# A change to a kernel

A Trainium2 kernel in raw Bass for eight cores. Each change is traced through the code before it is run; then its result is given, and at the end why.

## The inputs

From the reference program:

~~~python
kernel_name = 'mk_seq_preln_d1_jaxref_1024_ff8b7b'
def setup_inputs(seed: int = 0):
    np.random.seed(seed)
    _w = jnp.asarray
    def _L0_attn_setup():
        import jax, jax.numpy as jnp
        import numpy as np
        D = 1024
        key = jax.random.key(seed)
        k0, k1, k2, k3 = jax.random.split(key, 4)
        x = jax.random.normal(k0, (4, 2048, D), dtype=jnp.float32)
        Wk = jax.random.normal(k1, (D, D), dtype=jnp.float32) * 0.02
        Wq = jax.random.normal(k2, (D, D), dtype=jnp.float32) * 0.02
        Wv = jax.random.normal(k3, (D, D), dtype=jnp.float32) * 0.02
        return {'x': x, 'Wk': Wk, 'Wq': Wq, 'Wv': Wv}
    _L0_attn_in = _L0_attn_setup()
    def _L0_ffn_setup():
        import jax, jax.numpy as jnp
        import numpy as np
        B, S, IN, OUT = (4, 8192, 1024, 1024)
        EPS = 1e-06
        def _xla_quantized_matmul(x2d, weight_q, weight_scale):
            amax = jnp.max(jnp.abs(x2d), axis=-1, keepdims=True)
            x_scale = jnp.maximum(amax, EPS) / 127.0
            x_q = jnp.clip(jnp.round(x2d / x_scale), -128, 127).astype(jnp.int8)
            acc = jax.lax.dot_general(x_q, weight_q, (((1,), (1,)), ((), ())), preferred_element_type=jnp.int32)
            return acc.astype(jnp.float32) * x_scale * weight_scale[None, :]
        key = jax.random.key(seed)
        k1, k2, k3, k4 = jax.random.split(key, 4)
        x = jax.random.normal(k1, (B, S, IN), dtype=jnp.float32)
        weight_q = jax.random.randint(k2, (OUT, IN), -128, 128, dtype=jnp.int32).astype(jnp.int8)
        weight_scale = jax.random.uniform(k3, (OUT,), dtype=jnp.float32, minval=0.001, maxval=0.01)
        bias = jax.random.normal(k4, (OUT,), dtype=jnp.float32) * 0.01
        return {'x': x, 'weight_q': weight_q, 'weight_scale': weight_scale, 'bias': bias}
    _L0_ffn_in = _L0_ffn_setup()
    _d = {
        "L0_attn_x": _L0_attn_in["x"],
        "L0_attn_Wk": _L0_attn_in["Wk"],
        "L0_attn_Wq": _L0_attn_in["Wq"],
        "L0_attn_Wv": _L0_attn_in["Wv"],
        "L0_ffn_weight_q": _L0_ffn_in["weight_q"],
        "L0_ffn_weight_scale": _L0_ffn_in["weight_scale"],
        "L0_ffn_bias": _L0_ffn_in["bias"],
    }
    _x0 = _d["L0_attn_x"]
    _d["L0_attn_x"] = jax.random.normal(jax.random.fold_in(jax.random.key(seed), 1), (8, 2048, 1024), dtype=_x0.dtype)
    del _x0
    return _d
~~~

## The kernel

This version passes the check below. Parts that the changes do not touch are left out, as marked.

~~~python
import numpy as np
import ml_dtypes
from contextlib import ExitStack
import concourse.bass as bass
import concourse.mybir as mybir
from concourse.bass_utils import run_bass_kernel_spmd
F32 = mybir.dt.float32
BF16 = mybir.dt.bfloat16
I8 = mybir.dt.int8
AF = mybir.ActivationFunctionType
ALU = mybir.AluOpType
AX = mybir.AxisListType
S, D = 2048, 1024
NT = S // 128
KC = D // 128
C_RND = 12582912.0
NEG_MASK = -1.0e30
LN_EPS = 1e-5
Q_EPS = 1e-6
NQB = 6
NV = 2 * NT
NM = 2 * KC
NQ = 2 * KC
NF = 2 * KC
FPT = 4
NX = 6
NT0 = 4
NTA = 6
ORDER = [t for z in range(NT // 2) for t in (NT - 1 - z, z)]
LAGA = 2
LAG = 4
LATE = NT - LAG - 1
NTP = NT - 2
SEMS = (
    "d_wqt", "d_wsb", "d_bb",
    "d_wv0", "d_wv1", "d_wv2", "d_wv3", "d_wv4", "d_wv5", "d_wv6", "d_wv7", "d_wq0", "d_wq1", "d_wq2", "d_wq3",
    "d_wk0", "d_wk1", "d_wk2", "d_wk3",
    "d_x0", "d_x1", "d_x2", "d_x3", "d_x4", "d_x5",
    "d_xr0", "d_xr1", "d_y0", "d_y1", "d_AT0", "d_AT1", "d_xqT0", "d_xqT1",
    "s_zero", "s_eps", "s_bn", "s_stat", "s_ln", "s_rstd", "s_xn",
    "s_trx", "s_xnT0", "s_xnT", "s_grp", "s_evV", "s_evW", "s_evF0", "s_evF",
    "s_sc", "s_max", "s_bias", "s_exp", "s_lsum", "s_linv",
    "s_av", "s_x1", "s_x1b",
    "s_bn2", "s_stat2", "s_negm2", "s_ln2", "s_rstd2", "s_nmr2", "s_xn1",
# ... lines 45 to 47 left out
def build_nc():
    nc = bass.Bass("TRN2", target_bir_lowering=False,
                   dynamic_dma_scratch_size=8192)
    x_h = nc.dram_tensor("x", [S, D], F32, kind="ExternalInput").ap()
    wqT_h = nc.dram_tensor("wqT", [D, D], F32, kind="ExternalInput").ap()
    wkT_h = nc.dram_tensor("wkT", [D, D], F32, kind="ExternalInput").ap()
    wv_h = nc.dram_tensor("wv", [D, D], F32, kind="ExternalInput").ap()
    wqt_h = nc.dram_tensor("wqt", [D, D], I8, kind="ExternalInput").ap()
    wsb_h = nc.dram_tensor("wsb", [128, D], F32, kind="ExternalInput").ap()
    bb_h = nc.dram_tensor("bb", [128, D], F32, kind="ExternalInput").ap()
    x0_h = nc.dram_tensor("x0", [128, 128 + D], F32, kind="ExternalInput").ap()
    y_h = nc.dram_tensor("y", [S, D], F32, kind="ExternalOutput").ap()
    off = [(nc.sbuf_base + 31) & ~31]
    def at(name, shape, dtype):
        nbytes = int(np.prod(shape[1:])) * mybir.dt.size(dtype)
        nbytes = (nbytes + 31) & ~31
        h = nc.alloc_sbuf_tensor_at(name, shape, dtype, offset=off[0])
        off[0] += nbytes
        return h
# ... lines 67 to 72 left out
    xnT = at("xnT", [128, KC * S], BF16)
    Vt = at("Vt", [128, NT * D], BF16)
    R = off[0]
    wqTs = at("wqT_sb", [128, KC * D], BF16)
    wkTs = at("wkT_sb", [128, KC * D], BF16)
    off[0] = R
    QT = at("QT", [128, KC * S], BF16)
    R = off[0]
    wvs = at("wv_sb", [128, KC * D], BF16)
    off[0] = R
    wqt = at("wqt_sb", [128, KC * D], BF16)
    Wm = at("Wm", [128, KC * D], BF16)
    zeros = Vt[:, NT * D - 128:NT * D]
    x0i = at("x0i", [128, 128 + D], F32)
    R = off[0] - 4 * D
    ident = x0i[:, 0:64].bitcast(BF16)
    mask = x0i[:, 64:128].bitcast(BF16)
    xbuf = [x0i[:, 128:128 + D]] + [at(f"xbuf{i}", [128, D], F32) for i in range(1, NX)]
    xnbuf = [at(f"xnbuf{i}", [128, D], BF16) for i in range(3)]
# ... lines 92 to 106 left out
    psBF = nc.alloc_psum_tensor("psBF", [128, 2048], BF16)
    psF1 = nc.alloc_psum_tensor("psF1", [128, 1024], F32)
    psF2 = nc.alloc_psum_tensor("psF2", [128, 1024], F32)
    psF3 = nc.alloc_psum_tensor("psF3", [128, 1024], F32)
    def psT(par):
        return psBF[:, par * 1024:(par + 1) * 1024]
    def psQ(b):
        t_ = (psF1, psF2, psF3)[b // 2]
        return t_[:, (b % 2) * 512:(b % 2 + 1) * 512]
    psS = (psF1, psF2)
    psMM = psF3
    psFF = psBF[:].bitcast(F32)
# ... lines 119 to 123 left out
    HALVES = [slice(0, 512), slice(512, 1024)]
    LAST = [slice(0, 512), slice(512, 768), slice(768, 1024)]
    def xn1_of(h):
        return xn1[:] if h < NT - 1 else A_sb[0][:].bitcast(F32)
    def xqf_of(h):
        return xqf[:] if h < NT - 1 else A_sb[1][:].bitcast(F32)
    def x1b_of(h):
        return x1b[h % 4] if h < NT - 1 else xr[(NT - 2) % 2]
    def t2_of(j):
        if j in (LATE + 1, NT - 1):
            return AT_sb[1][:].rearrange("p c r -> p (c r)").bitcast(F32)
        return xn1[:] if j == LATE + 2 else t2[:]
    def xqT_of(j):
        return AT_sb[0][:, 0:KC, :] if j == NTP - 1 else xqT[j % 2][:]
    groups = [("v", t, sl) for sl in range(2) for t in range(NT0)]
    groups += [("v", t, sl) for t in range(NT0, NT) for sl in range(2)]
    groups += [("m", ac, sl) for sl in range(2) for ac in range(KC)]
    groups += [("q", c, b4) for b4 in (3, 0, 2, 1) for c in range(KC)]
    def grp_dst(kind, c, b4):
        if kind == "v":
            return Vt[:, c * D + b4 * 512: c * D + (b4 + 1) * 512]
        if kind == "m":
            return Wm[:, c * D + b4 * 512: c * D + (b4 + 1) * 512]
        return QT[:, c * S + b4 * 512: c * S + (b4 + 1) * 512]
    def grp_ops(kind, c, b4, kc):
        if kind == "v":
            return (xnT[:, kc * S + c * 128: kc * S + (c + 1) * 128],
                    wvs[:, (b4 * KC + kc) * 512: (b4 * KC + kc + 1) * 512])
        if kind == "m":
            return (wqTs[:, kc * D + c * 128: kc * D + (c + 1) * 128],
                    wkTs[:, kc * D + b4 * 512: kc * D + (b4 + 1) * 512])
        return (Wm[:, kc * D + c * 128: kc * D + (c + 1) * 128],
                xnT[:, kc * S + b4 * 512: kc * S + (b4 + 1) * 512])
    def halves(i):
        nch = ORDER[i] + 1
        return [(lo, min(lo + 8, nch)) for lo in range(0, nch, 8)]
    def nhalf(i):
        return sum(len(halves(n)) for n in range(i + 1))
    def half_left(i, k):
        for n in range(i - 1, -1, -1):
            if len(halves(n)) > k:
                return nhalf(n - 1) + k + 1
        return 0
    def wide(i):
        return sum(len(halves(n)) == 2 for n in range(i + 1))
    with ExitStack() as ctx:
        e = ctx.enter_context
        sem = {s: e(nc.semaphore(s)) for s in SEMS}
        def wait(eng, name, n):
            if n > 0:
                eng.wait_ge(sem[name], n)
        def wait_x(eng, t):
            eng.wait_ge(sem[f"d_x{t % NX}"], 16 * (t // NX + 1))
        def sync_program(sy):
            sy.dma_start(x0i[:], x0_h).then_inc(sem["d_x0"], 16)
            for t in range(1, NT):
                if t in (4, 5):
                    sy.wait_ge(sem[f"d_wv{(4, 6)[t - 4]}"], 16)
                if t >= NX:
                    sy.wait_ge(sem["s_xn"], t - NX + 1)
                sy.dma_start(xbuf[t % NX][:], x_h[t * 128:(t + 1) * 128, :]).then_inc(
                    sem[f"d_x{t % NX}"], 16)
            sy.wait_ge(sem["d_wk3"], 16)
            sy.dma_start(wsb[:], wsb_h).then_inc(sem["d_wsb"], 16)
            sy.dma_start(bb[:], bb_h).then_inc(sem["d_bb"], 16)
            for it in range(NT + LAG + 1):
                i, r, m, j = it, it - 1, it - LAGA - 1, it - LAG - 1
                if 0 <= r < NT:
                    tr = ORDER[r]
                    if r >= 2:
                        sy.wait_ge(sem["s_x1"], 2 * (r - 1))
                    sy.dma_start(xr[r % 2][:], x_h[tr * 128:(tr + 1) * 128, :]).then_inc(
                        sem[f"d_xr{r % 2}"], 16)
                if 0 <= m < NTP:
                    sy.wait_ge(sem["s_rnd"], m + 1)
                    if m == NTP - 1:
                        sy.wait_ge(sem["s_av"], 2 * (NT - 1))
                    elif m >= 2:
                        sy.wait_ge(sem["s_ffn"], 2 * (m - 1))
                    sy.dma_start_transpose(xqT_of(m), xq[m % 2][:]).then_inc(
                        sem[f"d_xqT{m % 2}"], 16)
                if 0 <= j < NTP:
                    tj = ORDER[j]
                    if j <= LATE:
                        sy.wait_ge(sem["s_out"], j + 1)
                    else:
                        sy.wait_ge(sem["s_outh"], 2 * (j - LATE))
                    sy.dma_start(y_h[tj * 128:(tj + 1) * 128, :], outf[j % 2][:]).then_inc(
                        sem[f"d_y{j % 2}"], 16)
                if i < NT:
                    nch = ORDER[i] + 1
                    sy.wait_ge(sem["s_exp"], nhalf(i))
                    if i >= 2:
                        sy.wait_ge(sem["s_av"], 2 * (i - 1))
                    sy.dma_start_transpose(AT_sb[i % 2][:, 0:nch, :],
                                           A_sb[i % 2][:, 0:nch * 128]).then_inc(
                        sem[f"d_AT{i % 2}"], 16)
            j = NTP
            rows = slice(ORDER[j] * 128, (ORDER[j] + 1) * 128)
            sy.wait_ge(sem["s_outl"], 1)
            sy.dma_start(y_h[rows, HALVES[0]], t2_of(j)[:, HALVES[0]]).then_inc(sem["d_y0"], 16)
            sy.wait_ge(sem["s_outh"], 2 * (NTP - LATE) - 1)
            sy.dma_start(y_h[rows, HALVES[1]], t2_of(j)[:, HALVES[1]]).then_inc(sem["d_y0"], 16)
            j = NT - 1
            rows = slice(ORDER[j] * 128, (ORDER[j] + 1) * 128)
            for n, cols in enumerate(LAST):
                sy.wait_ge(sem["s_outl"], n + 2)
                sy.dma_start(y_h[rows, cols], t2_of(j)[:, cols]).then_inc(sem["d_y1"], 16)
            sy.wait_ge(sem["d_y0"], 16 * (NTP // 2 + 2))
            sy.wait_ge(sem["d_y1"], 16 * (NTP // 2 + len(LAST)))
        def gpsimd_program(g):
            def load_pair(w_sb, w_dram, p, name):
                g.dma_start(
                    w_sb[:, 2 * p * D:(2 * p + 2) * D].rearrange("p (c d) -> p c d", d=D),
                    w_dram[p * 256:(p + 1) * 256, :].rearrange("(c p) d -> p c d", p=128)
                ).then_inc(sem[name], 16)
            for p in range(8):
                g.dma_start(wvs[:, p * D:(p + 1) * D],
                            wv_h[p * 128:(p + 1) * 128, :]).then_inc(sem[f"d_wv{p}"], 16)
            wait_x(g, NT0 + 1)
            for p in range(4):
                load_pair(wqTs, wqT_h, p, f"d_wq{p}")
                load_pair(wkTs, wkT_h, p, f"d_wk{p}")
            g.wait_ge(sem["s_grp"], NV)
            g.dma_start(wqt[:].rearrange("p (c d) -> p c d", d=D),
                        wqt_h.rearrange("(c p) d -> p c d", p=128)).then_inc(sem["d_wqt"], 16)
            g.wait_ge(sem["d_bb"], 16)
            def add_bias(h):
                g.wait_ge(sem["s_x1"], 2 * (h + 1))
                if 4 <= h < NT - 1:
                    g.wait_ge(sem["s_out"], h - 3)
                g.tensor_add(x1b_of(h)[:], x1[h % 2][:], bb[:]).then_inc(sem["s_x1b"], 1)
            def add_out(j):
                g.wait_ge(sem["s_t2"], 2 * (j + 1))
                g.wait_ge(sem["s_x1b"], j + 1)
                if j >= 2:
                    g.wait_ge(sem[f"d_y{j % 2}"], 16 * (j // 2))
                g.tensor_add(outf[j % 2][:], t2_of(j), x1b_of(j)[:]).then_inc(sem["s_out"], 1)
            for i in range(LAGA, NT):
                add_bias(i - LAGA)
                if 0 <= i - LAG < LATE:
                    add_out(i - LAG)
            add_bias(NT - 2)
            add_bias(NT - 1)
            add_out(LATE)
            for j in range(LATE + 1, NTP):
                for sl in range(2):
                    g.wait_ge(sem["s_t2"], 2 * j + sl + 1)
                    g.wait_ge(sem["s_x1b"], j + 1)
                    g.wait_ge(sem[f"d_y{j % 2}"], 16 * (j // 2))
                    g.tensor_add(outf[j % 2][:, HALVES[sl]], t2_of(j)[:, HALVES[sl]],
                                 x1b_of(j)[:, HALVES[sl]]).then_inc(sem["s_outh"], 1)
            j = NTP
            g.wait_ge(sem["s_t2"], 2 * (j + 1))
            g.wait_ge(sem["s_x1b"], j + 1)
            g.tensor_add(t2_of(j)[:, HALVES[1]], t2_of(j)[:, HALVES[1]],
                         x1b_of(j)[:, HALVES[1]]).then_inc(sem["s_outh"], 1)
        def tensor_program(te):
            def transposes(t):
                te.wait_ge(sem["s_xn"], t + 1)
                wait(te, "s_xnT0", min(t - 1, NTA))
                wait(te, "s_xnT", t - 1 - NTA)
                for c in range(KC):
                    ins = te.transpose(psT(t % 2)[:, c * 128:(c + 1) * 128],
                                       xnbuf[t % 3][:, c * 128:(c + 1) * 128], ident)
                ins.then_inc(sem["s_trx"], 1)
            def bank_free(g):
                if g >= NQB:
                    if g - NQB < NV:
                        te.wait_ge(sem["s_evV"], g - NQB + 1)
                    else:
                        te.wait_ge(sem["s_evW"], g - NQB - NV + 1)
            def group(g):
                bank_free(g)
                for kc in range(KC):
                    lhsT, rhs = grp_ops(*groups[g], kc)
                    ins = te.matmul(psQ(g % NQB), lhsT, rhs, start=(kc == 0),
                                    stop=(kc == KC - 1))
                ins.then_inc(sem["s_grp"], 1)
            def six_groups(g0, names):
                for kc in range(KC):
                    if kc % 2 == 0:
                        for name in names:
                            te.wait_ge(sem[f"{name}{kc // 2}"], 16)
                    for g in range(g0, g0 + NQB):
                        if kc == 0:
                            bank_free(g)
                        lhsT, rhs = grp_ops(*groups[g], kc)
                        ins = te.matmul(psQ(g % NQB), lhsT, rhs, start=(kc == 0),
                                        stop=(kc == KC - 1))
                        if kc == KC - 1:
                            ins.then_inc(sem["s_grp"], 1)
            def idle_turns(n):
                for _ in range(n):
                    te.matmul(psQ(NQB - 1)[:, 0:128], zeros, zeros, start=True, stop=True)
            def first_values(sl, q, tiles):
                te.wait_ge(sem[f"d_wv{sl * 4 + q}"], 16)
                for t in tiles:
                    te.wait_ge(sem["s_xnT0"], t + 1)
                    g = sl * NT0 + t
                    if q == 0:
                        bank_free(g)
                    for kc in (2 * q, 2 * q + 1):
                        lhsT, rhs = grp_ops("v", t, sl, kc)
                        ins = te.matmul(psQ(g % NQB), lhsT, rhs, start=(kc == 0),
                                        stop=(kc == KC - 1))
                    if q == 3:
                        ins.then_inc(sem["s_grp"], 1)
            te.wait_ge(sem["s_zero"], 1)
            idle_turns(80)
            transposes(0)
            idle_turns(16)
            first_values(0, 0, (0,))
            idle_turns(12)
            transposes(1)
            idle_turns(15)
            first_values(0, 0, (1,))
            first_values(0, 1, (0, 1))
            idle_turns(4)
            transposes(2)
            first_values(0, 2, (0, 1))
            first_values(0, 3, (0, 1))
            for q in range(4):
                first_values(0, q, (2,))
            transposes(3)
            first_values(1, 0, (0, 1, 2))
            first_values(1, 1, (0, 1, 2))
            for q in range(4):
                first_values(0, q, (3,))
            first_values(1, 0, (3,))
            first_values(1, 1, (3,))
            first_values(1, 2, (0, 1, 2, 3))
            first_values(1, 3, (0, 1))
            transposes(4)
            first_values(1, 3, (2, 3))
            for t in range(NT0, NT):
                if t < NTA:
                    te.wait_ge(sem["s_xnT0"], t + 1)
                else:
                    te.wait_ge(sem["s_xnT"], t + 1 - NTA)
                group(2 * t)
                if t + 1 < NT:
                    transposes(t + 1)
                group(2 * t + 1)
            six_groups(NV, ["d_wq", "d_wk"])
            for g in range(NV + NQB, NV + NM):
                group(g)
            te.wait_ge(sem["s_evW"], NM // 2)
            for g in range(NV + NM, NV + NM + NQ):
                if g == NV + NM + KC // 2:
                    te.wait_ge(sem["s_evW"], NM)
                group(g)
            def late_queries(f):
                if 2 <= f < FPT + 2:
                    te.wait_ge(sem["s_evF0"], f - 1)
                elif f >= 2:
                    te.wait_ge(sem["s_evF"], f - 1 - FPT)
                for kc in range(KC):
                    lhsT, rhs = grp_ops(*groups[NV + NM + NQ + f], kc)
                    ins = te.matmul(psFF[:, (f % 2) * 512:(f % 2 + 1) * 512], lhsT, rhs,
                                    start=(kc == 0), stop=(kc == KC - 1))
                ins.then_inc(sem["s_grp"], 1)
            def scores(i):
                ti = ORDER[i]
                for k, (lo, hi) in enumerate(halves(i)):
                    if i == 0:
                        te.wait_ge(sem["s_evW"], NM + NQ - 2 + 2 * k)
                    wait(te, "s_exp", half_left(i, k))
                    nb = (hi - lo) * 128
                    for kc in range(KC):
# ... lines 394 to 434 left out
            def feed_forward_last(cols):
                te.wait_ge(sem["s_xqT"], 1)
                te.wait_ge(sem["s_xqTl"], 1)
                te.wait_ge(sem["s_t2"], 2 * (LATE + 2))
                for kc in range(KC):
                    ins = te.matmul(psFFN(NT - 1, cols), xqT_of(NT - 1)[:, kc, :],
                                    wqt[:, kc * D + cols.start: kc * D + cols.stop],
                                    start=(kc == 0), stop=(kc == KC - 1))
                ins.then_inc(sem["s_ffn"], 1)
# ... lines 444 to 459 left out
                    te.wait_ge(sem["s_evF"], NF - FPT)
# ... lines 461 to 476 left out
            for cols in LAST:
                feed_forward_last(cols)
        def vector_program(v):
            v.memset(zeros, 0.0).then_inc(sem["s_zero"], 1)
            v.memset(eps[:, 0:1], LN_EPS).then_inc(sem["s_eps"], 1)
            v.memset(eps[:, 2:3], C_RND).then_inc(sem["s_cst"], 1)
            v.memset(eps[:, 3:4], -C_RND).then_inc(sem["s_cst"], 1)
            def stats(t):
                stt = st1[t % 4]
                wait_x(v, t)
                for k in range(2):
                    v.bn_stats(stt[:, 6 * k:6 * k + 6],
                               xbuf[t % NX][:, k * 512:(k + 1) * 512]).then_inc(sem["s_bn"], 1)
                v.wait_ge(sem["s_bn"], 2 * t + 2)
                v.bn_aggr(stt[:, 12:14], stt[:, 0:12]).then_inc(sem["s_stat"], 1)
            def normalize(t):
                stt = st1[t % 4]
                v.wait_ge(sem["s_rstd"], t + 1)
                wait(v, "s_trx", t - 2)
                v.tensor_scalar(xnbuf[t % 3][:], xbuf[t % NX][:], stt[:, 12:13], stt[:, 17:18],
                                ALU.subtract, ALU.mult).then_inc(sem["s_xn"], 1)
            def copy_out(t):
                v.wait_ge(sem["s_trx"], t + 1)
                v.tensor_copy(
                    xnT[:].rearrange("p (c s) -> p c s", s=S)[:, :, t * 128:(t + 1) * 128],
                    psBF[:].rearrange("p (q c u) -> p q c u", q=2, u=128)[:, t % 2]
                ).then_inc(sem["s_xnT"], 1)
            for t in range(NT):
                stats(t)
                if t > NTA:
                    copy_out(t - 1)
                normalize(t)
            copy_out(NT - 1)
            for n, (kind, c, b4) in enumerate(groups[NV:NV + NM + NQ]):
                v.wait_ge(sem["s_grp"], NV + n + 1)
                v.tensor_copy(grp_dst(kind, c, b4), psQ((NV + n) % NQB)).then_inc(sem["s_evW"], 1)
            def row_max(i):
                stt = st3[i % 6]
                hv = halves(i)
                for k, (lo, hi) in enumerate(hv):
                    v.wait_ge(sem["s_sc"], nhalf(i - 1) + k + 1)
                    v.reduce_max(stt[:, k:k + 1], psS[k][:, 0:(hi - lo) * 128],
                                 axis=AX.X).then_inc(sem["s_max"], 1)
                v.wait_ge(sem["s_max"], nhalf(i))
                if len(hv) == 2:
                    v.tensor_scalar(stt[:, 2:3], stt[:, 0:1], stt[:, 1:2], -1.0 / 32.0,
                                    ALU.max, ALU.mult).then_inc(sem["s_bias"], 1)
                else:
                    v.tensor_scalar(stt[:, 2:3], stt[:, 0:1], -1.0 / 32.0, None,
                                    ALU.mult).then_inc(sem["s_bias"], 1)
# ... lines 527 to 589 left out
            def quant_scale(h):
                abs_max(h)
                scales(h)
# ... lines 593 to 602 left out
                v.tensor_add(t2_of(j)[:, cols], t2_of(j)[:, cols],
                             x1b_of(j)[:, cols]).then_inc(sem["s_outl"], 1)
            def copy_queries(f):
                v.wait_ge(sem["s_grp"], NV + NM + NQ + f + 1)
                v.tensor_copy(grp_dst(*groups[NV + NM + NQ + f]),
                              psFF[:, (f % 2) * 512:(f % 2 + 1) * 512]).then_inc(sem["s_evF0"], 1)
            for i in range(NT):
                h, m, j = i - LAGA, i - LAGA - 1, i - LAG
# ... lines 611 to 653 left out
        def scalar_program(s):
            s.wait_ge(sem["s_eps"], 1)
            s.activation(eps[:, 1:2], eps[:, 0:1], AF.Exp)
            def rstd(t):
                stt = st1[t % 4]
                s.wait_ge(sem["s_stat"], t + 1)
                s.activation(stt[:, 16:17], stt[:, 13:14], AF.Ln,
                             bias=eps[:, 0:1]).then_inc(sem["s_ln"], 1)
                s.wait_ge(sem["s_ln"], t + 1)
                s.activation(stt[:, 17:18], stt[:, 16:17], AF.Exp,
                             scale=-0.5).then_inc(sem["s_rstd"], 1)
            def copy_values(gs):
                for g in gs:
                    s.wait_ge(sem["s_grp"], g + 1)
                    s.copy(grp_dst(*groups[g]), psQ(g % NQB)).then_inc(sem["s_evV"], 1)
            def copy_out(t):
                s.wait_ge(sem["s_trx"], t + 1)
                s.copy(xnT[:].rearrange("p (c s) -> p c s", s=S)[:, :, t * 128:(t + 1) * 128],
                       psBF[:].rearrange("p (q c u) -> p q c u", q=2, u=128)[:, t % 2]
                       ).then_inc(sem["s_xnT0"], 1)
            for t in range(NT0):
                rstd(t)
                if t < NT0 - 1:
                    copy_out(t)
            copy_values((0, 1))
            copy_out(NT0 - 1)
            copy_values((2, 3))
            rstd(NT0)
            copy_values((4, 5))
            copy_out(NT0)
            rstd(NT0 + 1)
            copy_values((6, 7))
            copy_out(NT0 + 1)
            rstd(NT0 + 2)
            for t in range(NT0, NT):
                copy_values((2 * t, 2 * t + 1))
                if t + 3 < NT:
                    rstd(t + 3)
            def scale_rows(m):
                s.wait_ge(sem["s_inv"], m + 1)
                wait(s, "s_rnd", m)
                s.activation(xqf_of(m), xn1_of(m), AF.Identity,
                             scale=st3[m % 6][:, 28:29]).then_inc(sem["s_xqf"], 1)
            def scale_round(m):
# ... lines 698 to 700 left out
                if m == NT - 1:
                    s.wait_ge(sem["d_AT1"], 16 * (NT // 2))
                s.activation(xqf_of(m), xn1_of(m), AF.Identity, scale=st3[m % 6][:, 28:29],
                             bias=eps[:, 2:3]).then_inc(sem["s_xqf"], 1)
# ... lines 705 to 717 left out
            def normalize2(h):
# ... lines 719 to 730 left out
                if h < NT - 1:
                    wait(s, "s_xqf", h)
                else:
                    s.wait_ge(sem["d_AT0"], 16 * (NT // 2))
                s.activation(xn1_of(h), x1[h % 2][:], AF.Identity, scale=hst[:, 24:25],
                             bias=hst[:, 25:26]).then_inc(sem["s_xn1"], 1)
            def copy_queries(f):
                s.wait_ge(sem["s_grp"], NV + NM + NQ + f + 1)
                s.copy(grp_dst(*groups[NV + NM + NQ + f]),
                       psFF[:, (f % 2) * 512:(f % 2 + 1) * 512]).then_inc(sem["s_evF"], 1)
            for i in range(NT):
                h, m = i - LAGA, i - LAGA - 1
# ... lines 743 to 768 left out
_NC_CACHE = None
def _get_nc():
    global _NC_CACHE
    if _NC_CACHE is None:
        _NC_CACHE = build_nc()
    return _NC_CACHE
def kernel(L0_attn_x, L0_attn_Wk, L0_attn_Wq, L0_attn_Wv,
           L0_ffn_weight_q, L0_ffn_weight_scale, L0_ffn_bias):
    x = np.ascontiguousarray(np.asarray(L0_attn_x, dtype=np.float32))
    wkT = np.ascontiguousarray(np.asarray(L0_attn_Wk, dtype=np.float32).T)
    wqT = np.ascontiguousarray(np.asarray(L0_attn_Wq, dtype=np.float32).T)
    wv = np.ascontiguousarray(np.asarray(L0_attn_Wv, dtype=np.float32).reshape(
        4, 2, 128, 2, 512).transpose(3, 0, 2, 1, 4).reshape(D, D))
    wqt = np.ascontiguousarray(np.asarray(L0_ffn_weight_q).T)
    wsb = np.ascontiguousarray(np.broadcast_to(
        np.asarray(L0_ffn_weight_scale, dtype=np.float32)[None, :], (128, D)))
    bb = np.ascontiguousarray(np.broadcast_to(
        np.asarray(L0_ffn_bias, dtype=np.float32)[None, :], (128, D)))
    r = np.arange(128)
    mask = np.where(r[:, None] >= r[None, :], 0.0, NEG_MASK).astype(ml_dtypes.bfloat16)
    ident = np.eye(128).astype(ml_dtypes.bfloat16)
    idm = np.ascontiguousarray(np.concatenate([ident, mask], axis=1)).view(np.float32)
    nc = _get_nc()
    in_maps = [dict(x=x[b], x0=np.ascontiguousarray(np.concatenate([idm, x[b, 0:128]], axis=1)),
                    wqT=wqT, wkT=wkT, wv=wv, wqt=wqt,
                    wsb=wsb, bb=bb) for b in range(8)]
    res = run_bass_kernel_spmd(nc, in_maps, core_ids=list(range(8)))
    out = np.stack([np.asarray(res.results[b]["y"]) for b in range(8)], axis=0)
    return out.astype(np.float32)
~~~

## The check

Each version is built for the chip and then run in the instruction-level simulator with its race detector on. The run must end, and the outputs must be finite and agree with the reference within bounds. A version can fail by a data race, a semaphore race, a deadlock, NaN or inf, wrong values, a read of memory that it has not written, or a refusal by the build. The simulator fills memory that was never written with NaN and refuses most reads of bytes that still belong to an earlier tile.

## Change 1, to the kernel above

~~~diff
--- before.py
+++ after.py
@@ -21,11 +21,13 @@
 NV = 2 * NT
 NM = 2 * KC
 NQ = 2 * KC
+NMQ = NM + KC
+NQ3 = NMQ + NV - 4
+NG = NM + NV + NQ
 NF = 2 * KC
 FPT = 4
 NX = 6
 NT0 = 4
-NTA = 6
 ORDER = [t for z in range(NT // 2) for t in (NT - 1 - z, z)]
 LAGA = 2
 LAG = 4
@@ -33,12 +35,13 @@
 NTP = NT - 2
 SEMS = (
     "d_wqt", "d_wsb", "d_bb",
-    "d_wv0", "d_wv1", "d_wv2", "d_wv3", "d_wv4", "d_wv5", "d_wv6", "d_wv7", "d_wq0", "d_wq1", "d_wq2", "d_wq3",
-    "d_wk0", "d_wk1", "d_wk2", "d_wk3",
+    "d_wl0", "d_wl1", "d_wl2", "d_wl3", "d_wl4", "d_wl5", "d_wl6", "d_wl7",
+    "d_wr0", "d_wr1", "d_wr2", "d_wr3",
+    "d_wv0", "d_wv1", "d_wv2", "d_wv3", "d_wv4", "d_wv5", "d_wv6", "d_wv7",
     "d_x0", "d_x1", "d_x2", "d_x3", "d_x4", "d_x5",
-    "d_xr0", "d_xr1", "d_y0", "d_y1", "d_AT0", "d_AT1", "d_xqT0", "d_xqT1",
+    "d_xT0", "d_xT1", "d_xT2", "d_xr0", "d_xr1", "d_y0", "d_y1", "d_AT0", "d_AT1", "d_xqT0", "d_xqT1",
     "s_zero", "s_eps", "s_bn", "s_stat", "s_ln", "s_rstd", "s_xn",
-    "s_trx", "s_xnT0", "s_xnT", "s_grp", "s_evV", "s_evW", "s_evF0", "s_evF",
+    "s_wq", "s_wk", "s_trx", "s_xnTa", "s_xnTd", "s_grp", "s_eva", "s_evd", "s_evF0", "s_evF",
     "s_sc", "s_max", "s_bias", "s_exp", "s_lsum", "s_linv",
     "s_av", "s_x1", "s_x1b",
     "s_bn2", "s_stat2", "s_negm2", "s_ln2", "s_rstd2", "s_nmr2", "s_xn1",
@@ -49,8 +52,8 @@
     nc = bass.Bass("TRN2", target_bir_lowering=False,
                    dynamic_dma_scratch_size=8192)
     x_h = nc.dram_tensor("x", [S, D], F32, kind="ExternalInput").ap()
-    wqT_h = nc.dram_tensor("wqT", [D, D], F32, kind="ExternalInput").ap()
-    wkT_h = nc.dram_tensor("wkT", [D, D], F32, kind="ExternalInput").ap()
+    wl_h = nc.dram_tensor("wl", [D, D + 512], F32, kind="ExternalInput").ap()
+    wr_h = nc.dram_tensor("wr", [D // 2, D], F32, kind="ExternalInput").ap()
     wv_h = nc.dram_tensor("wv", [D, D], F32, kind="ExternalInput").ap()
     wqt_h = nc.dram_tensor("wqt", [D, D], I8, kind="ExternalInput").ap()
     wsb_h = nc.dram_tensor("wsb", [128, D], F32, kind="ExternalInput").ap()
@@ -82,7 +85,12 @@
     off[0] = R
     wqt = at("wqt_sb", [128, KC * D], BF16)
     Wm = at("Wm", [128, KC * D], BF16)
-    zeros = Vt[:, NT * D - 128:NT * D]
+    zeros = at("zeros", [128, 128], BF16)
+    WL = D + 512
+    wlf = [Vt[:].bitcast(F32)[:, p * WL:(p + 1) * WL] for p in range(5)]
+    wlf += [xnT[:].bitcast(F32)[:, p * WL:(p + 1) * WL] for p in range(3)]
+    wrf = [xnT[:].bitcast(F32)[:, 3 * WL + p * D:3 * WL + (p + 1) * D] for p in range(3)]
+    wrf += [wvs[:].bitcast(F32)[:, 0:D]]
     x0i = at("x0i", [128, 128 + D], F32)
     R = off[0] - 4 * D
     ident = x0i[:, 0:64].bitcast(BF16)
@@ -110,9 +118,11 @@
     psF3 = nc.alloc_psum_tensor("psF3", [128, 1024], F32)
     def psT(par):
         return psBF[:, par * 1024:(par + 1) * 1024]
-    def psQ(b):
-        t_ = (psF1, psF2, psF3)[b // 2]
-        return t_[:, (b % 2) * 512:(b % 2 + 1) * 512]
+    def psG(g):
+        b = g if g in (6, 7) else (g + 2) % 6 if g < 6 else g % 6
+        if b >= 6:
+            return psBF[:].bitcast(F32)[:, (b - 6) * 512:(b - 5) * 512]
+        return (psF1, psF2, psF3)[b // 2][:, (b % 2) * 512:(b % 2 + 1) * 512]
     psS = (psF1, psF2)
     psMM = psF3
     psFF = psBF[:].bitcast(F32)
@@ -135,10 +145,17 @@
         return xn1[:] if j == LATE + 2 else t2[:]
     def xqT_of(j):
         return AT_sb[0][:, 0:KC, :] if j == NTP - 1 else xqT[j % 2][:]
-    groups = [("v", t, sl) for sl in range(2) for t in range(NT0)]
-    groups += [("v", t, sl) for t in range(NT0, NT) for sl in range(2)]
-    groups += [("m", ac, sl) for sl in range(2) for ac in range(KC)]
-    groups += [("q", c, b4) for b4 in (3, 0, 2, 1) for c in range(KC)]
+    groups = [("m", ac, sl) for sl in range(2) for ac in range(KC)]
+    groups += [("q", c, 0) for c in range(KC)]
+    groups += [("v", t, sl) for t in range(NT - 2) for sl in range(2)]
+    groups += [("q", c, 3) for c in range(KC)]
+    groups += [("v", t, sl) for t in range(NT - 2, NT) for sl in range(2)]
+    groups += [("q", c, b4) for b4 in (2, 1) for c in range(KC)]
+    by_act = [groups[g][0] == "v" or g < KC and g % 2 == 0 or KC <= g < NM for g in range(NG)]
+    def values(t):
+        return NMQ + 2 * t + (KC if t >= NT - 2 else 0)
+    def nev(g):
+        return sum(a == by_act[g] for a in by_act[:g + 1])
     def grp_dst(kind, c, b4):
         if kind == "v":
             return Vt[:, c * D + b4 * 512: c * D + (b4 + 1) * 512]
@@ -174,16 +191,35 @@
                 eng.wait_ge(sem[name], n)
         def wait_x(eng, t):
             eng.wait_ge(sem[f"d_x{t % NX}"], 16 * (t // NX + 1))
+        def n_xT(t):
+            return len(range(t, NT0 - 1, -3))
+        def wait_copied(eng, g):
+            eng.wait_ge(sem["s_eva" if by_act[g] else "s_evd"], nev(g))
         def sync_program(sy):
-            sy.dma_start(x0i[:], x0_h).then_inc(sem["d_x0"], 16)
-            for t in range(1, NT):
-                if t in (4, 5):
-                    sy.wait_ge(sem[f"d_wv{(4, 6)[t - 4]}"], 16)
+            def load_rows(t):
                 if t >= NX:
                     sy.wait_ge(sem["s_xn"], t - NX + 1)
                 sy.dma_start(xbuf[t % NX][:], x_h[t * 128:(t + 1) * 128, :]).then_inc(
                     sem[f"d_x{t % NX}"], 16)
-            sy.wait_ge(sem["d_wk3"], 16)
+            for p in range(8):
+                sy.dma_start(wlf[p], wl_h[p * 128:(p + 1) * 128, :]).then_inc(
+                    sem[f"d_wl{p}"], 16)
+            for p in range(4):
+                sy.dma_start(wrf[p], wr_h[p * 128:(p + 1) * 128, :]).then_inc(
+                    sem[f"d_wr{p}"], 16)
+            sy.dma_start(x0i[:], x0_h).then_inc(sem["d_x0"], 16)
+            for t in range(1, NT0):
+                load_rows(t)
+            sy.wait_ge(sem["d_wv5"], 16)
+            load_rows(NT0)
+            load_rows(NT0 + 1)
+            for t in range(NT0, NT):
+                if t + 2 < NT:
+                    load_rows(t + 2)
+                sy.wait_ge(sem["s_xn"], t + 1)
+                sy.dma_start_transpose(
+                    xnT[:].rearrange("p (c s) -> p c s", s=S)[:, :, t * 128:(t + 1) * 128],
+                    xnbuf[t % 3][:]).then_inc(sem[f"d_xT{t % 3}"], 16)
             sy.dma_start(wsb[:], wsb_h).then_inc(sem["d_wsb"], 16)
             sy.dma_start(bb[:], bb_h).then_inc(sem["d_bb"], 16)
             for it in range(NT + LAG + 1):
@@ -232,19 +268,12 @@
             sy.wait_ge(sem["d_y0"], 16 * (NTP // 2 + 2))
             sy.wait_ge(sem["d_y1"], 16 * (NTP // 2 + len(LAST)))
         def gpsimd_program(g):
-            def load_pair(w_sb, w_dram, p, name):
-                g.dma_start(
-                    w_sb[:, 2 * p * D:(2 * p + 2) * D].rearrange("p (c d) -> p c d", d=D),
-                    w_dram[p * 256:(p + 1) * 256, :].rearrange("(c p) d -> p c d", p=128)
-                ).then_inc(sem[name], 16)
+            wait_x(g, 1)
+            g.wait_ge(sem["s_wk"], 12)
             for p in range(8):
                 g.dma_start(wvs[:, p * D:(p + 1) * D],
                             wv_h[p * 128:(p + 1) * 128, :]).then_inc(sem[f"d_wv{p}"], 16)
-            wait_x(g, NT0 + 1)
-            for p in range(4):
-                load_pair(wqTs, wqT_h, p, f"d_wq{p}")
-                load_pair(wkTs, wkT_h, p, f"d_wk{p}")
-            g.wait_ge(sem["s_grp"], NV)
+            g.wait_ge(sem["s_grp"], NG)
             g.dma_start(wqt[:].rearrange("p (c d) -> p c d", d=D),
                         wqt_h.rearrange("(c p) d -> p c d", p=128)).then_inc(sem["d_wqt"], 16)
             g.wait_ge(sem["d_bb"], 16)
@@ -281,105 +310,72 @@
         def tensor_program(te):
             def transposes(t):
                 te.wait_ge(sem["s_xn"], t + 1)
-                wait(te, "s_xnT0", min(t - 1, NTA))
-                wait(te, "s_xnT", t - 1 - NTA)
+                if t < 2:
+                    wait_copied(te, 6 + t)
+                else:
+                    te.wait_ge(sem["s_xnTa"], t - 1)
                 for c in range(KC):
                     ins = te.transpose(psT(t % 2)[:, c * 128:(c + 1) * 128],
                                        xnbuf[t % 3][:, c * 128:(c + 1) * 128], ident)
                 ins.then_inc(sem["s_trx"], 1)
-            def bank_free(g):
-                if g >= NQB:
-                    if g - NQB < NV:
-                        te.wait_ge(sem["s_evV"], g - NQB + 1)
-                    else:
-                        te.wait_ge(sem["s_evW"], g - NQB - NV + 1)
+            def chunks(g, kcs):
+                for kc in kcs:
+                    lhsT, rhs = grp_ops(*groups[g], kc)
+                    ins = te.matmul(psG(g), lhsT, rhs, start=(kc == 0), stop=(kc == KC - 1))
+                if kcs[-1] == KC - 1:
+                    ins.then_inc(sem["s_grp"], 1)
             def group(g):
-                bank_free(g)
-                for kc in range(KC):
-                    lhsT, rhs = grp_ops(*groups[g], kc)
-                    ins = te.matmul(psQ(g % NQB), lhsT, rhs, start=(kc == 0),
-                                    stop=(kc == KC - 1))
-                ins.then_inc(sem["s_grp"], 1)
-            def six_groups(g0, names):
-                for kc in range(KC):
-                    if kc % 2 == 0:
-                        for name in names:
-                            te.wait_ge(sem[f"{name}{kc // 2}"], 16)
-                    for g in range(g0, g0 + NQB):
-                        if kc == 0:
-                            bank_free(g)
-                        lhsT, rhs = grp_ops(*groups[g], kc)
-                        ins = te.matmul(psQ(g % NQB), lhsT, rhs, start=(kc == 0),
-                                        stop=(kc == KC - 1))
-                        if kc == KC - 1:
-                            ins.then_inc(sem["s_grp"], 1)
+                wait_copied(te, g - 6)
+                chunks(g, range(KC))
             def idle_turns(n):
                 for _ in range(n):
-                    te.matmul(psQ(NQB - 1)[:, 0:128], zeros, zeros, start=True, stop=True)
-            def first_values(sl, q, tiles):
-                te.wait_ge(sem[f"d_wv{sl * 4 + q}"], 16)
-                for t in tiles:
-                    te.wait_ge(sem["s_xnT0"], t + 1)
-                    g = sl * NT0 + t
-                    if q == 0:
-                        bank_free(g)
-                    for kc in (2 * q, 2 * q + 1):
-                        lhsT, rhs = grp_ops("v", t, sl, kc)
-                        ins = te.matmul(psQ(g % NQB), lhsT, rhs, start=(kc == 0),
-                                        stop=(kc == KC - 1))
-                    if q == 3:
-                        ins.then_inc(sem["s_grp"], 1)
+                    te.matmul(psG(3)[:, 0:128], zeros[:], zeros[:], start=True, stop=True)
             te.wait_ge(sem["s_zero"], 1)
-            idle_turns(80)
+            idle_turns(70)
+            for kc in range(KC):
+                te.wait_ge(sem["s_wq"], kc + 1)
+                te.wait_ge(sem["s_wk"], kc + 1)
+                for g in range(KC):
+                    chunks(g, (kc,))
+            for kcs in ((0, 1), (2, 3), (4, 5, 6, 7)):
+                te.wait_ge(sem["s_wk"], KC + kcs[-1] // 2 + 1)
+                for g in range(KC, KC + NQB):
+                    if kcs[0] == 0:
+                        wait_copied(te, g - KC)
+                    chunks(g, kcs)
             transposes(0)
-            idle_turns(16)
-            first_values(0, 0, (0,))
-            idle_turns(12)
+            group(NM - 2)
             transposes(1)
-            idle_turns(15)
-            first_values(0, 0, (1,))
-            first_values(0, 1, (0, 1))
-            idle_turns(4)
+            group(NM - 1)
             transposes(2)
-            first_values(0, 2, (0, 1))
-            first_values(0, 3, (0, 1))
-            for q in range(4):
-                first_values(0, q, (2,))
             transposes(3)
-            first_values(1, 0, (0, 1, 2))
-            first_values(1, 1, (0, 1, 2))
-            for q in range(4):
-                first_values(0, q, (3,))
-            first_values(1, 0, (3,))
-            first_values(1, 1, (3,))
-            first_values(1, 2, (0, 1, 2, 3))
-            first_values(1, 3, (0, 1))
-            transposes(4)
-            first_values(1, 3, (2, 3))
-            for t in range(NT0, NT):
-                if t < NTA:
-                    te.wait_ge(sem["s_xnT0"], t + 1)
-                else:
-                    te.wait_ge(sem["s_xnT"], t + 1 - NTA)
-                group(2 * t)
-                if t + 1 < NT:
-                    transposes(t + 1)
-                group(2 * t + 1)
-            six_groups(NV, ["d_wq", "d_wk"])
-            for g in range(NV + NQB, NV + NM):
-                group(g)
-            te.wait_ge(sem["s_evW"], NM // 2)
-            for g in range(NV + NM, NV + NM + NQ):
-                if g == NV + NM + KC // 2:
-                    te.wait_ge(sem["s_evW"], NM)
-                group(g)
+            te.wait_ge(sem["s_xnTa"], 3)
+            te.wait_ge(sem["s_xnTd"], 1)
+            for c in range(KC):
+                if c in (0, KC // 2):
+                    wait_copied(te, KC - 1 if c == 0 else NM - 1)
+                    wait_copied(te, KC - 2 if c == 0 else NM - 1)
+                group(NM + c)
+            for t in range(NT):
+                if t >= NT0:
+                    te.wait_ge(sem[f"d_xT{t % 3}"], 16 * n_xT(t))
+                for sl in range(2):
+                    if t == 0:
+                        for p in range(4 * sl, 4 * sl + 4):
+                            te.wait_ge(sem[f"d_wv{p}"], 16)
+                    group(values(t) + sl)
+                if t == NT - 3:
+                    for u in (NT - 2, NT - 1):
+                        te.wait_ge(sem[f"d_xT{u % 3}"], 16 * n_xT(u))
+                    for c in range(KC):
+                        group(NQ3 + c)
             def late_queries(f):
                 if 2 <= f < FPT + 2:
                     te.wait_ge(sem["s_evF0"], f - 1)
                 elif f >= 2:
                     te.wait_ge(sem["s_evF"], f - 1 - FPT)
                 for kc in range(KC):
-                    lhsT, rhs = grp_ops(*groups[NV + NM + NQ + f], kc)
+                    lhsT, rhs = grp_ops(*groups[NG + f], kc)
                     ins = te.matmul(psFF[:, (f % 2) * 512:(f % 2 + 1) * 512], lhsT, rhs,
                                     start=(kc == 0), stop=(kc == KC - 1))
                 ins.then_inc(sem["s_grp"], 1)
@@ -387,7 +383,8 @@
                 ti = ORDER[i]
                 for k, (lo, hi) in enumerate(halves(i)):
                     if i == 0:
-                        te.wait_ge(sem["s_evW"], NM + NQ - 2 + 2 * k)
+                        wait_copied(te, NG - 3 + 2 * k)
+                        wait_copied(te, NQ3 + KC - 1)
                     wait(te, "s_exp", half_left(i, k))
                     nb = (hi - lo) * 128
                     for kc in range(KC):
@@ -477,7 +474,7 @@
             for cols in LAST:
                 feed_forward_last(cols)
         def vector_program(v):
-            v.memset(zeros, 0.0).then_inc(sem["s_zero"], 1)
+            v.memset(zeros[:], 0.0).then_inc(sem["s_zero"], 1)
             v.memset(eps[:, 0:1], LN_EPS).then_inc(sem["s_eps"], 1)
             v.memset(eps[:, 2:3], C_RND).then_inc(sem["s_cst"], 1)
             v.memset(eps[:, 3:4], -C_RND).then_inc(sem["s_cst"], 1)
@@ -492,24 +489,48 @@
             def normalize(t):
                 stt = st1[t % 4]
                 v.wait_ge(sem["s_rstd"], t + 1)
-                wait(v, "s_trx", t - 2)
+                if t - 3 < NT0:
+                    wait(v, "s_trx", t - 2)
+                else:
+                    v.wait_ge(sem[f"d_xT{t % 3}"], 16 * n_xT(t - 3))
                 v.tensor_scalar(xnbuf[t % 3][:], xbuf[t % NX][:], stt[:, 12:13], stt[:, 17:18],
                                 ALU.subtract, ALU.mult).then_inc(sem["s_xn"], 1)
-            def copy_out(t):
-                v.wait_ge(sem["s_trx"], t + 1)
+            def copy_groups(gs):
+                for g in gs:
+                    v.wait_ge(sem["s_grp"], g + 1)
+                    v.tensor_copy(grp_dst(*groups[g]), psG(g)).then_inc(sem["s_evd"], 1)
+            def cast_left(p):
+                v.wait_ge(sem[f"d_wl{p}"], 16)
+                v.tensor_copy(wkTs[:, p * D:p * D + 512], wlf[p][:, D:]).then_inc(
+                    sem["s_wk"], 1)
+            def cast_right(p):
+                v.wait_ge(sem[f"d_wr{p}"], 16)
                 v.tensor_copy(
-                    xnT[:].rearrange("p (c s) -> p c s", s=S)[:, :, t * 128:(t + 1) * 128],
-                    psBF[:].rearrange("p (q c u) -> p q c u", q=2, u=128)[:, t % 2]
-                ).then_inc(sem["s_xnT"], 1)
-            for t in range(NT):
-                stats(t)
-                if t > NTA:
-                    copy_out(t - 1)
+                    wkTs[:].rearrange("p (c d) -> p c d", d=D)[:, 2 * p:2 * p + 2, 512:],
+                    wrf[p].rearrange("p (c d) -> p c d", d=512)).then_inc(sem["s_wk"], 1)
+            for p in range(8):
+                cast_left(p)
+            cast_right(0)
+            copy_groups((1, 3, 5, 7))
+            for p in range(1, 4):
+                cast_right(p)
+            stats(0)
+            for t in range(NT0):
+                if t + 1 < NT0:
+                    stats(t + 1)
                 normalize(t)
-            copy_out(NT - 1)
-            for n, (kind, c, b4) in enumerate(groups[NV:NV + NM + NQ]):
-                v.wait_ge(sem["s_grp"], NV + n + 1)
-                v.tensor_copy(grp_dst(kind, c, b4), psQ((NV + n) % NQB)).then_inc(sem["s_evW"], 1)
+            v.wait_ge(sem["s_trx"], NT0)
+            v.tensor_copy(
+                xnT[:].rearrange("p (c s) -> p c s", s=S)[:, :, (NT0 - 1) * 128:NT0 * 128],
+                psBF[:].rearrange("p (q c u) -> p q c u", q=2, u=128)[:, (NT0 - 1) % 2]
+            ).then_inc(sem["s_xnTd"], 1)
+            copy_groups(range(NM, NMQ))
+            stats(NT0)
+            for t in range(NT0, NT):
+                if t + 1 < NT:
+                    stats(t + 1)
+                normalize(t)
+            copy_groups(range(NQ3, NQ3 + KC))
             def row_max(i):
                 stt = st3[i % 6]
                 hv = halves(i)
@@ -603,8 +624,8 @@
                 v.tensor_add(t2_of(j)[:, cols], t2_of(j)[:, cols],
                              x1b_of(j)[:, cols]).then_inc(sem["s_outl"], 1)
             def copy_queries(f):
-                v.wait_ge(sem["s_grp"], NV + NM + NQ + f + 1)
-                v.tensor_copy(grp_dst(*groups[NV + NM + NQ + f]),
+                v.wait_ge(sem["s_grp"], NG + f + 1)
+                v.tensor_copy(grp_dst(*groups[NG + f]),
                               psFF[:, (f % 2) * 512:(f % 2 + 1) * 512]).then_inc(sem["s_evF0"], 1)
             for i in range(NT):
                 h, m, j = i - LAGA, i - LAGA - 1, i - LAG
@@ -662,33 +683,39 @@
                 s.wait_ge(sem["s_ln"], t + 1)
                 s.activation(stt[:, 17:18], stt[:, 16:17], AF.Exp,
                              scale=-0.5).then_inc(sem["s_rstd"], 1)
-            def copy_values(gs):
+            def cast_rows(p):
+                s.wait_ge(sem[f"d_wl{p}"], 16)
+                s.copy(wqTs[:, p * D:(p + 1) * D], wlf[p][:, 0:D]).then_inc(sem["s_wq"], 1)
+            def copy_groups(gs):
                 for g in gs:
                     s.wait_ge(sem["s_grp"], g + 1)
-                    s.copy(grp_dst(*groups[g]), psQ(g % NQB)).then_inc(sem["s_evV"], 1)
+                    s.copy(grp_dst(*groups[g]), psG(g)).then_inc(sem["s_eva"], 1)
             def copy_out(t):
                 s.wait_ge(sem["s_trx"], t + 1)
                 s.copy(xnT[:].rearrange("p (c s) -> p c s", s=S)[:, :, t * 128:(t + 1) * 128],
                        psBF[:].rearrange("p (q c u) -> p q c u", q=2, u=128)[:, t % 2]
-                       ).then_inc(sem["s_xnT0"], 1)
-            for t in range(NT0):
-                rstd(t)
-                if t < NT0 - 1:
-                    copy_out(t)
-            copy_values((0, 1))
-            copy_out(NT0 - 1)
-            copy_values((2, 3))
+                       ).then_inc(sem["s_xnTa"], 1)
+            for p in range(8):
+                cast_rows(p)
+            copy_groups((0, 2, 4, 6, 8, 9))
+            rstd(0)
+            copy_groups((10,))
+            rstd(1)
+            copy_groups((11, 12))
+            rstd(2)
+            copy_groups((13,))
+            copy_out(0)
+            rstd(3)
+            copy_groups((14,))
+            copy_out(1)
+            copy_groups((15,))
+            copy_out(2)
             rstd(NT0)
-            copy_values((4, 5))
-            copy_out(NT0)
             rstd(NT0 + 1)
-            copy_values((6, 7))
-            copy_out(NT0 + 1)
-            rstd(NT0 + 2)
-            for t in range(NT0, NT):
-                copy_values((2 * t, 2 * t + 1))
-                if t + 3 < NT:
-                    rstd(t + 3)
+            for t in range(NT):
+                copy_groups((values(t), values(t) + 1))
+                if t + NT0 + 2 < NT:
+                    rstd(t + NT0 + 2)
             def scale_rows(m):
                 s.wait_ge(sem["s_inv"], m + 1)
                 wait(s, "s_rnd", m)
@@ -735,8 +762,8 @@
                 s.activation(xn1_of(h), x1[h % 2][:], AF.Identity, scale=hst[:, 24:25],
                              bias=hst[:, 25:26]).then_inc(sem["s_xn1"], 1)
             def copy_queries(f):
-                s.wait_ge(sem["s_grp"], NV + NM + NQ + f + 1)
-                s.copy(grp_dst(*groups[NV + NM + NQ + f]),
+                s.wait_ge(sem["s_grp"], NG + f + 1)
+                s.copy(grp_dst(*groups[NG + f]),
                        psFF[:, (f % 2) * 512:(f % 2 + 1) * 512]).then_inc(sem["s_evF"], 1)
             for i in range(NT):
                 h, m = i - LAGA, i - LAGA - 1
@@ -775,8 +802,11 @@
 def kernel(L0_attn_x, L0_attn_Wk, L0_attn_Wq, L0_attn_Wv,
            L0_ffn_weight_q, L0_ffn_weight_scale, L0_ffn_bias):
     x = np.ascontiguousarray(np.asarray(L0_attn_x, dtype=np.float32))
-    wkT = np.ascontiguousarray(np.asarray(L0_attn_Wk, dtype=np.float32).T)
-    wqT = np.ascontiguousarray(np.asarray(L0_attn_Wq, dtype=np.float32).T)
+    wkT = np.asarray(L0_attn_Wk, dtype=np.float32).T
+    wqT = np.asarray(L0_attn_Wq, dtype=np.float32).T
+    wl = np.ascontiguousarray(np.concatenate([wqT, wkT[:, 0:512]], axis=1))
+    wr = np.ascontiguousarray(wkT[:, 512:].reshape(4, 2, 128, 512).transpose(
+        0, 2, 1, 3).reshape(D // 2, D))
     wv = np.ascontiguousarray(np.asarray(L0_attn_Wv, dtype=np.float32).reshape(
         4, 2, 128, 2, 512).transpose(3, 0, 2, 1, 4).reshape(D, D))
     wqt = np.ascontiguousarray(np.asarray(L0_ffn_weight_q).T)
@@ -790,7 +820,7 @@
     idm = np.ascontiguousarray(np.concatenate([ident, mask], axis=1)).view(np.float32)
     nc = _get_nc()
     in_maps = [dict(x=x[b], x0=np.ascontiguousarray(np.concatenate([idm, x[b, 0:128]], axis=1)),
-                    wqT=wqT, wkT=wkT, wv=wv, wqt=wqt,
+                    wl=wl, wr=wr, wv=wv, wqt=wqt,
                     wsb=wsb, bb=bb) for b in range(8)]
     res = run_bass_kernel_spmd(nc, in_maps, core_ids=list(range(8)))
     out = np.stack([np.asarray(res.results[b]["y"]) for b in range(8)], axis=0)
~~~

### Trace

1. The diff, in order.
 - Constants: NMQ = 24, NQ3 = 24+32-4 = 52, NG = 64; NTA goes.
 - SEMS: `d_wl0-7`, `d_wr0-3`, `d_xT0-2`, `s_wq`, `s_wk`, `s_xnTa`, `s_xnTd`, `s_eva`, `s_evd` replace `d_wq*`, `d_wk*`, `s_xnT*`, `s_evV`, `s_evW`.
 - Inputs: `wl` [1024,1536] and `wr` [512,1024] replace wqT and wkT.
 - SBUF: `zeros` gets its own 256 B; fp32 staging `wlf`, `wrf` lies over Vt, xnT and wvs.
 - PSUM: `psG` replaces `psQ`, with groups 6 and 7 in psBF.
 - Group order: m, q0, v0-13, q3, v14-15, then late q.
 - Sync: weight loads first, and DMA transposes for tiles 4-15.
 - GpSimd: wv waits for `s_wk` 12, wqt for `s_grp` 64.
 - Tensor, vector and scalar programs: new orders, casts and copies. Host code: packing.

2. Staging extents. Vt is 16*1024*2 = 32768 B; five `wlf` take 5*1536*4 = 30720. xnT is 32768 B; three `wlf` (18432) plus three `wrf` (12288) make 30720. `wrf[3]` takes 4096 of the 16384 B in wvs. No extents overlap. SBUF grows by 256 B only.

3. Host layout. `wl` row p*128+r holds the wqT row, then wkT columns 0-511; the casts go to `wqTs[:, p*D:(p+1)*D]` and `wkTs[:, p*D:p*D + 512]`. `wr` reshapes to (4,2,128,512) and transposes (0,2,1,3), so each row holds chunks 2p and 2p+1, 512 wide. `cast_right` writes exactly those chunks at columns 512 and up. This agrees with `grp_ops("m")`.

4. Are the casts finished before each m read? For sl=0, chunk kc waits for `s_wq` and `s_wk` >= kc+1, and each engine casts p in order. For sl=1, `KC + kcs[-1] // 2 + 1` gives 9, 10, 12 for (0,1), (2,3), (4..7). `cast_right(0)` makes 9, (1) makes 10, (3) makes 12. Every chunk is covered.

5. Are banks freed properly? Groups 0-5 use banks 2,3,4,5,0,1, and groups 6, 7 use psBF's two. Groups 8-13 use g%6 = 2,3,4,5,0,1 and wait for group g-8, which held the same bank. Group 14 (bank 2) waits for 8 (bank 2), and from there g-6 always has the same bank. Interleaved accumulation has one open group per bank, so `first_mm` clearing whole banks, as the Trainium skill's PSUM page states, harms nothing. The idle matmuls use bank 5 before group 3 starts it.

6. Do `nev` counts match the copy order? The scalar engine copies 0,2,4,6,8,...,15, then v: nev(6)=4, nev(8)=5, nev(15)=12, nev(24)=13. The vector engine copies 1,3,5,7,16-23,52-59: nev(7)=4, nev(16)=5, nev(52)=13, nev(59)=20. `values(14)` = 24+28+8 = 60. Each semaphore has one incrementing engine whose queue is strict FIFO, so no count is met by another increment.

7. psBF turns from groups 6, 7 to transposes. `transposes(0)` writes bank 6 after `wait_copied(te, 6)`, and `transposes(1)` bank 7 after group 7. Tiles 2 and 3 wait for `s_xnTa` 1 and 2, the copies of tiles 0 and 1. The vector copy of tile 3 reads bank 7 while the scalar copy of tile 2 reads bank 6: different banks. Late queries come after `s_xnTa` 3 and `s_xnTd` 1.

8. Could the start deadlock? Vector: left casts, right(0), copies 1,3,5,7 (needs `s_grp` 8, which needs only casts 1-8), right(1..3), stats(0), stats(1), normalize(0). Scalar: copies 0,2,4,6,8,9, rstd(0), copy 10, rstd(1). Group 8 completes after `s_wk` 12, which the vector engine gives without waiting for rstd. rstd(1) needs stats(1), issued before normalize(0). rstd(3) needs stats(3), which follows normalize(1). `copy_out(0)` needs `s_trx` 1, from normalize(0). Groups 14 and 15 follow `transposes(0)` and `transposes(1)`. Each wait points backwards.

9. Is staging overwritten early? `copy_out(0)` writes xnT after `s_trx` 1; the tensor engine had by then waited for `s_wq` 8 and `s_wk` 12, so all casts had read. wv loads into wvs after `g.wait_ge(sem["s_wk"], 12)`, which covers `wrf[3]`. Vt is written from group 24 on, later still. QT lies over wqTs/wkTs; its first copy waits for `s_grp` 17, after all sixteen m groups.

10. q0 reads. c=0..3 uses Wm columns 0-511, groups 0-7: waits for 7 (vector) and 6 (scalar) cover both copiers. c=4 waits for 15. The xnT columns 0-511 are tiles 0-3, covered by `s_xnTa` 3 and `s_xnTd` 1.

11. The DMA transposes. n_xT: 4,5,6 give 1; 7 gives 2; 13, 14, 15 give 4. normalize(4..6) waits for `s_trx` 2..4; normalize(7) writes xnbuf[1] after `d_xT1` 16. The tile 7 transpose is issued after `s_xn` 8, so tile 4's has landed and no two transfers on one semaphore are in flight. All transposes come from sync, so the skill's DMA warning about two transposing streams does not bite. Dtype is bf16, destination SBUF, 128 partitions, start offsets t*256 B from a 32-byte-aligned base. The destination view is [128,8,128] with a chunk step of 4096 B and contiguous 256 B rows, and matches the c, r arrangement that the AT transpose uses. Is the stepped chunk dimension legal? It steps within the partition, the partition stays in dim 0, and the skill's constraint table has no contiguity condition.

12. Middle and end loops. Sync at t loads t+2 (waits for `s_xn` t-3), then waits for `s_xn` t+1. Vector needs stats(t+1) before normalize(t); row t+1 was loaded one trip before. rstd(t+6) follows v(t); for t=0, rstd(6) needs stats(6), placed before normalize(5), whose rstd(5) is already past. Last, rstd(15) follows v9, while the tensor engine needs tile 15 after v13. st1 has four slots: stats(t+1) reuses t-3's, whose normalize is past. The row-4 load waits for `d_wv5`, which needs only `s_wk` and `d_x1`. No cycle.

13. q3 and the tail. Group 52 reads tiles 12-15: `d_xT1` 64 was waited for at t=13, then `d_xT2` and `d_xT0` 64. Group 58 waits for 52 by the vector engine, which copies after normalize(15). Group 60 waits for 54. wqt over wvs waits for `s_grp` 64, after v15 in group 63.

14. Scores(0). k=0 writes banks 0,1 after group 61; k=1 writes banks 2,3 after 63; `wait_copied(te, NQ3 + KC - 1)` covers q3 and banks 4,5. Vt is fully copied by 63. Buffers laid over xnbuf: printed sync code first reaches `s_exp`, which follows scores and all d_xT waits. The bodies of scores, attend and the buffer lines are partly left out and are not judged.

15. Weighing. No printed line gives a fault. The riskiest new access is the asynchronous transpose read of xnbuf and write into xnT over old staging; it is closed by `v.wait_ge(sem[f"d_xT{t % 3}"], 16 * n_xT(t - 3))`, the tensor engine's d_xT waits and the `s_wk` 12 chain. The remaining doubt is the stepped transpose destination. The forecast is a pass.

Verdict before the run: it passes the check (chance of passing: 84 in 100).

### Result

The version passed the check. It also gave the right result on a Trainium2 chip.

## Why change 1 passed

A near version failed with a data race:

~~~text
RaceCondition: Single-core race (core 0)
READ(QT_62) without proper synchronization with prior op WRITE(QT_62) which is DVE instruction #100, but this READ is only synchronized with DVE instructions through #99.
Prior Instruction I-2535 : DVE TensorCopy out=[dt.bfloat16@QT_62_set+13824:[[16384, 128], [1, 512]]] in=[dt.float32@psF2_set:[[1024, 128], [1, 512]]]  update:S[s_evd]++1
Current Instruction I-1182 :  PE Matmult out=[dt.float32@psF1_set:[[1024, 128], [1, 512]]] in=[dt.bfloat16@xnT_58_set+12288:[[16384, 128], [1, 512]], dt.bfloat16@QT_62_set+14208:[[16384, 128], [1, 128]]] start_tensor_calc=False stop_tensor_calc=False tile_size=(128, 128) tile_position=(0, 0) 
~~~

From that version to this one (the hunks that bear on the fault; 4 others are left out):

~~~diff
--- before.py
+++ after.py
@@ -23,4 +23,5 @@
 NQ = 2 * KC
 NMQ = NM + KC
+NQ3 = NMQ + NV - 4
 NG = NM + NV + NQ
 NF = 2 * KC
@@ -147,7 +148,11 @@
     groups = [("m", ac, sl) for sl in range(2) for ac in range(KC)]
     groups += [("q", c, 0) for c in range(KC)]
-    groups += [("v", t, sl) for t in range(NT) for sl in range(2)]
-    groups += [("q", c, b4) for b4 in (3, 2, 1) for c in range(KC)]
-    by_act = [g < NM and (g >= KC or g % 2 == 0) or NMQ <= g < NMQ + NV for g in range(NG)]
+    groups += [("v", t, sl) for t in range(NT - 2) for sl in range(2)]
+    groups += [("q", c, 3) for c in range(KC)]
+    groups += [("v", t, sl) for t in range(NT - 2, NT) for sl in range(2)]
+    groups += [("q", c, b4) for b4 in (2, 1) for c in range(KC)]
+    by_act = [groups[g][0] == "v" or g < KC and g % 2 == 0 or KC <= g < NM for g in range(NG)]
+    def values(t):
+        return NMQ + 2 * t + (KC if t >= NT - 2 else 0)
     def nev(g):
         return sum(a == by_act[g] for a in by_act[:g + 1])
@@ -377,4 +385,5 @@
                     if i == 0:
                         wait_copied(te, NG - 3 + 2 * k)
+                        wait_copied(te, NQ3 + KC - 1)
                     wait(te, "s_exp", half_left(i, k))
                     nb = (hi - lo) * 128
~~~

The place that breaks most easily is the first score block. `scores(0)` handles tile 15, so every `kc` reads a `QT` slice that only the eight `q`, b4=3 groups write.

In the near version those were groups 56 to 63. At k=0 `wait_copied(te, NG - 3 + 2 * k)` waited only for group 61, the sixth of them. The message shows the gap. The write at QT+13824 is 6*2048+1536, the c=6 copy (group 62), and the read at QT+14208 is 6*2048+1920, chunk 6 of tile 15. The reader was synchronized through DVE #99, and the writer is #100.

Here the `groups` lines move those eight to 52 to 59 and put v14 and v15 last. Waits on 61 and 63 now follow the scalar engine's `s_eva`, which does not show the vector copies of groups 58 and 59. `wait_copied(te, NQ3 + KC - 1)` waits for group 59, `s_evd` 20, so all eight slices are in place. Waits on 61 and 63 still free banks 0-1 and 2-3. The old kernel computed b4=3 first, so its `s_evW` wait of 30 already covered counts 17 to 24.

The deciding rule comes from the message and the code: a read of what another engine wrote needs a wait that covers its last writer, directly or through a chain of other waits.

The trace in hindsight. The forecast was right. Step 14 decided it: it names `wait_copied(te, NQ3 + KC - 1)` as covering q3, and step 6 had counted nev(59)=20 and shown that the two copiers use separate semaphores. Step 14 gave that line half a sentence, without working out which `QT` slices tile 15 reads, and step 15 named the DMA transpose as riskiest instead. The doubt on the stepped transpose destination is settled by the simulator pass and by the right result on the chip. Step 14 left the unprinted parts of `scores` and `attend` open and did not rest on them.

To carry over. When groups are reordered or copies are divided between two engines, recompute for each later reader which group writes its last operand slice and whether some wait covers that group's copy, directly or through a chain of other waits; a wait that frees banks counts only if it reaches that copy.
